# A change to a kernel

A Trainium2 kernel in raw Bass. Each change is traced through the code before it is run; then its result is given, and at the end why.

## The inputs

From the reference program:

~~~python
kernel_name = 'mk_metaformer_d1_conv_nhwc96_1182cf'
_drawn_inputs = setup_inputs
def setup_inputs(seed: int = 0):
    np.random.seed(seed)
    _w = jnp.asarray
    def _rec_inputs():
        import jax
        import jax.numpy as jnp
        _gk = jax.random.key(seed)
        x = 0.0001108 + 1 * jax.random.normal(jax.random.fold_in(_gk, 1), (32, 112, 112, 96), jnp.float32)
        return x
    x = _rec_inputs()
    def _L0_conv_setup():
        import jax, jax.numpy as jnp
        import numpy as np
        CH = 96
        key = jax.random.key(seed)
        x = jax.random.normal(key, (32, 112, 112, CH), dtype=jnp.float32)
        base = jnp.array([[1.0, 0.0, -1.0], [0.0, 1.0, 0.0], [-1.0, 0.0, 1.0]], dtype=jnp.float32)
        kernel = jnp.tile(base[:, :, None, None], (1, 1, 1, CH))
        return {'x': x, 'kernel': kernel}
    _L0_conv_all = _L0_conv_setup()
    _L0_conv_in = {k: v for k, v in _L0_conv_all.items() if k in ('kernel', )}
    del _L0_conv_all
    def _L0_ffn_setup():
        import jax, jax.numpy as jnp
        import numpy as np
        def _float_quantize(x, exp_bits, man_bits):
            bias = 2 ** (exp_bits - 1) - 1
            _, e = jnp.frexp(x)
            e = e - 1
            e = jnp.maximum(e, 1 - bias)
            scale = jnp.exp2((e - man_bits).astype(x.dtype))
            q = jnp.round(x / scale) * scale
            max_val = jnp.asarray((2.0 - 2.0 ** (-man_bits)) * 2.0 ** bias, x.dtype)
            q = jnp.where(jnp.abs(q) > max_val, jnp.sign(q) * jnp.inf, q)
            return jnp.where(x == 0, jnp.zeros_like(x), q)
        EXP_MUL, MAN_MUL = (5, 2)
        EXP_ACC, MAN_ACC = (5, 10)
        q_mul = lambda x: _float_quantize(x, EXP_MUL, MAN_MUL)
        q_acc = lambda x: _float_quantize(x, EXP_ACC, MAN_ACC)
        def _qlinear(x, W, b):
            y = q_acc(jnp.einsum('bsk,nk->bsn', q_mul(x), q_mul(W)))
            return q_acc(y + q_mul(b))
        key = jax.random.key(seed)
        ks = jax.random.split(key, 5)
        n_embd, hidden = (96, 4 * 96)
        B, S = (16, 4096)
        s_in = 1.0 / np.sqrt(n_embd)
        s_h = 1.0 / np.sqrt(hidden)
        return {'x': jax.random.normal(ks[0], (B, S, n_embd), jnp.float32), 'W1': jax.random.normal(ks[1], (hidden, n_embd), jnp.float32) * s_in, 'b1': jax.random.normal(ks[2], (hidden,), jnp.float32) * s_in, 'W2': jax.random.normal(ks[3], (n_embd, hidden), jnp.float32) * s_h, 'b2': jax.random.normal(ks[4], (n_embd,), jnp.float32) * s_h}
    _L0_ffn_all = _L0_ffn_setup()
    _L0_ffn_in = {k: v for k, v in _L0_ffn_all.items() if k in ('W1', 'b1', 'W2', 'b2', )}
    del _L0_ffn_all
    return {
        "x": x,
        "L0_conv_kernel": _L0_conv_in["kernel"],
        "L0_ffn_W1": _L0_ffn_in["W1"],
        "L0_ffn_b1": _L0_ffn_in["b1"],
        "L0_ffn_W2": _L0_ffn_in["W2"],
        "L0_ffn_b2": _L0_ffn_in["b2"],
    }
def setup_inputs(seed=0):
    import zlib
    import numpy as np
    out = dict(_drawn_inputs(seed))
    spreads = {}
    factors = {'L0_ffn_b2': 4.08}
    for name, (base, spread) in spreads.items():
        noise = np.random.default_rng([zlib.crc32(name.encode()), seed]).standard_normal(out[name].shape)
        drawn = base * np.exp(spread * noise) if base else spread * noise
        out[name] = jnp.asarray(drawn.astype(out[name].dtype))
    for name, factor in factors.items():
        out[name] = (out[name] * factor).astype(out[name].dtype)
    return out
~~~

## The kernel

This version passes the check below. Lines that stand in the diff are not repeated here, as marked.

~~~python
from contextlib import ExitStack
import concourse.bass as bass
from concourse import mybir
F32 = mybir.dt.float32
F16 = mybir.dt.float16
F8 = mybir.dt.float8e5
I16 = mybir.dt.int16
U16 = mybir.dt.uint16
ALU = mybir.AluOpType
ACT = mybir.ActivationFunctionType
TAPS = 3
# ... lines 12 to 20 stand in the diff
def metaformer(nc, x, conv_kernel, w1, b1, w2, b2, bands, out):
    B, H, W, C = x.shape
    HID = w1.shape[0]
    P = 128
    J = HID // P
# ... lines 26 to 38 stand in the diff
        def ps(name, shape):
# ... lines 40 to 49 stand in the diff
        hid = sb("hid", [P, 2, J, CW * H], F16)
        y = sb("y", [H, 2, CW, C], F16)
        w1t = sb("w1t", [C, HID], F16)
        w2t = sb("w2t", [P, J, C], F16)
        b1q = sb("b1q", [P, J], F32)
# ... lines 55 to 90 stand in the diff
        w_mm, w_copied = sem("w_mm"), sem("w_copied")
# ... lines 92 to 102 stand in the diff
        hid_mm, hid_cast, hid_biased, hid_quant = sem("hid_mm"), sem("hid_cast"), sem("hid_biased"), sem("hid_quant")
# ... lines 104 to 139 stand in the diff
                pool.affine_select(out=shift, in_=ones[0:TAPS, :], pattern=[[1, 2 * H]], compare_op=ALU.is_equal,
                                   fill=0.0, base=-(H - 2), channel_multiplier=-1).then_inc(consts, 1)
                pool.affine_select(out=eye3, in_=ones[0:TAPS, 0:TAPS], pattern=[[1, TAPS]], compare_op=ALU.is_equal,
                                   fill=0.0, base=0, channel_multiplier=-1).then_inc(consts, 1)
# ... lines 144 to 217 stand in the diff
                pe.wait_ge(prep, 2)
                for j in range(J):
                    mm = pe.matmul(hid_ps[0:C, 0, 0, P * j:P * j + P], w_16[:, C * j:C * j + C], ident[:, :],
                                   start=True, stop=True)
                mm.then_inc(w_mm, 1)
                pe.wait_ge(prep, 4)
                for j in range(J):
# ... lines 225 to 234 stand in the diff
                def to_channels(r, c, u):
                    n = 2 * (LOOP * r + c - FFN_AT) + u
# ... lines 237 to 243 stand in the diff
                    mm.then_inc(xt_mm, 1)
                def ffn1(r, c, j):
                    n = J * (LOOP * r + c - FFN_AT) + j
                    k = (J * (c - FFN_AT) + j) % 2
                    if j == 0:
                        wait(pe, xt_copied, 2 * (LOOP * r + c - FFN_AT) + 2)
                    wait(pe, hid_cast, n - 1)
                    for u in range(2):
                        mm = pe.matmul(hid_ps[:, k, u, 0:HALF * H], w1t[:, P * j:P * j + P],
                                       xt[:, c % 2, HALF * H * u:HALF * H * (u + 1)], start=True, stop=True)
                    mm.then_inc(hid_mm, 1)
                def ffn2(r, c, u):
                    n = 2 * (LOOP * r + c - FFN_AT) + u
                    if u == 0:
                        wait(pe, hid_quant, LOOP * r + c - FFN_AT + 1)
                    wait(pe, y_cast, n)
                    for w in range(HALF):
                        tok = slice((HALF * u + w) * H, (HALF * u + w + 1) * H)
                        for j in range(J):
# ... lines 263 to 307 stand in the diff
                act.wait_ge(w_mm, 1)
                nc.scalar.activation(w1t[:, :], hid_ps[0:C, 0, 0, 0:HID], ACT.Identity).then_inc(w_copied, 1)
# ... lines 310 to 320 stand in the diff
                                         ACT.Identity).then_inc(xt_copied, 1)
                def cast_hid(r, c, j):
                    k = (J * (c - FFN_AT) + j) % 2
                    wait(act, hid_mm, J * (LOOP * r + c - FFN_AT) + j + 1)
                    if j == 0:
                        wait(act, y_mm, 2 * (LOOP * r + c - FFN_AT) - 2)
                    nc.scalar.activation(hid[:, c % 2, j, :].rearrange("p (u n) -> p u n", u=2),
                                         hid_ps[:, k, :, 0:HALF * H], ACT.Identity).then_inc(hid_cast, 1)
                def cast_y(r, c, u):
                    n = 2 * (LOOP * r + c - FFN_AT) + u
                    wait(act, y_mm, n + 1)
                    wait(act, summed, n - 3)
                    nc.scalar.activation(y[:, c % 2, HALF * u:HALF * u + HALF, :],
                                         y_ps[0:H, 0:HALF * C].rearrange("p (w c) -> p w c", c=C),
                                         ACT.Identity).then_inc(y_cast, 1)
# ... lines 336 to 359 stand in the diff
                        copy_xt(r, c, 0)
                    if norm:
                        normalise(r, c - 1, 0, 2)
# ... lines 363 to 388 stand in the diff
                dve.wait_ge(w_mm, 1)
                dve.wait_ge(w2_in, 16)
                dve.tensor_copy(w_8[0:C, :], w2f, saturate=False).then_inc(prep, 1)
                dve.wait_ge(prep, 3)
# ... lines 393 to 415 stand in the diff
                    dve.tensor_scalar(hid[:, c % 2, j, :], hid[:, c % 2, j, :], b1q[:, j:j + 1], None,
                                      ALU.add).then_inc(hid_biased, 1)
                def quantise(r, c):
                    n = LOOP * r + c - FFN_AT
                    wait(dve, hid_biased, J * n + J)
# ... lines 421 to 433 stand in the diff
                    dst = y[:, c % 2, HALF * u:HALF * u + HALF, :]
# ... lines 435 to 467 stand in the diff
                        dve.scalar_tensor_tensor(out=neg_mean[:, c % 2, :], in0=stats[:, 1, :, 1], scalar=-1.0,
# ... lines 469 to 509 stand in the diff
    import numpy as np
    import concourse.bacc as bacc
    from concourse.bass_utils import run_bass_kernel_spmd
    nc = bacc.Bacc("TRN2", target_bir_lowering=False, num_devices=1,
                   dynamic_dma_scratch_size=1024)
    arrays, args = {}, []
    for name in _INS:
        a = np.ascontiguousarray(inputs[name])
# ... lines 518 to 524 stand in the diff
    return r.results[0]["out"]
~~~

## The check

Each version is built for the chip and then run in the instruction-level simulator with its race detector on. The run must end, and the outputs must be finite and agree with the reference within bounds. A version can fail by a data race, a semaphore race, a deadlock, NaN or inf, wrong values, a read of memory that it has not written, or a refusal by the build. The simulator fills memory that was never written with NaN and refuses most reads of bytes that still belong to an earlier tile.

## Change 1, to the kernel above

~~~diff
--- before.py
+++ after.py
@@ -12,9 +12,9 @@
 CW = 8
 HALF = CW // 2
 CG = 4
-LAG = 4
-CONV_FROM = LAG + 1
-BAND_RING = 4
+BAND_RING = 3
+NORM_RING = 4
+FFN_RING = 7
 EPS_C = 1e-6
 EPS_T = 1e-5
 ROUND8 = 2.0 ** 31
@@ -26,13 +26,11 @@
     CHUNKS = W // CW
     GROUPS = C // CG
     NB = TAPS * C
-    BAND = TAPS * CG * H
+    PAIRS = GROUPS // 2
+    CONV_STEPS = PAIRS
     assert W % CW == 0 and C % CG == 0 and HID % P == 0 and HALF * H <= 512 and CG * W <= 512
-    assert B % 2 == 0 and 2 * CHUNKS % 4 == 0 and GROUPS * 2 % BAND_RING == 0
-    steps = CHUNKS - CONV_FROM
-    per_step = [[] for _ in range(CHUNKS)]
-    for g in range(GROUPS):
-        per_step[CONV_FROM + g * steps // GROUPS].append(g)
+    assert B % 2 == 0 and B >= 4 and CONV_STEPS <= CHUNKS - 2
+    assert 2 * PAIRS % BAND_RING == 0 and 2 * CHUNKS % NORM_RING == 0 and 2 * CHUNKS % FFN_RING == 0
     with ExitStack() as ctx:
         def sb(name, shape, dt):
             return ctx.enter_context(nc.sbuf_tensor(name, shape, dt))
@@ -40,10 +38,11 @@
             return ctx.enter_context(nc.psum_tensor(name, shape, F32))
         def sem(name):
             return ctx.enter_context(nc.semaphore(name))
-        images = sb("images", [H, 4, W, C], F32)
-        xs = [images[:, i] for i in range(2)]
-        ln = [images[:, 2 + i] for i in range(2)]
-        band_ring = sb("band_ring", [H, BAND_RING, TAPS, CG, H], F32)
+        images = sb("images", [H, 2, W, C], F32)
+        xn = sb("xn", [H, NORM_RING, CW, C], F32)
+        xf = sb("xf", [P, FFN_RING, CW, C], F32)
+        kept_bands = sb("kept_bands", [H, PAIRS, TAPS * CG, H], F32)
+        band_ring = sb("band_ring", [H, BAND_RING, TAPS * CG, H], F32)
         centred = sb("centred", [H, CW, C], F32)
         xq = sb("xq", [H, 2, CW, C], F8)
         xt = sb("xt", [C, 2, CW * H], F16)
@@ -55,36 +54,37 @@
         b2q = sb("b2q", [H, C], F16)
         ident = sb("ident", [P, P], F16)
         stats = sb("stats", [H, 2, CW, 3], F32)
-        inv_var = sb("inv_var", [H, 2, CW], F32)
+        std = sb("std", [H, 2, CW], F32)
         rstd = sb("rstd", [H, 2, 2, CW], F32)
         neg_mean = sb("neg_mean", [H, 2, CW], F32)
-        zero = sb("zero", [P, 1], F32)
+        eps = sb("eps", [H, 2], F32)
         conv_ps = ps("conv_ps", [P, 2, 512])
         xt_ps = ps("xt_ps", [P, 512])
         hid_ps = ps("hid_ps", [P, 2, 2, 512])
         y_ps = ps("y_ps", [P, 512])
-        assert NB * H <= 3 * W * C
-        band_stage = images[:, 1:4].rearrange("p i w c -> p (i w c)")[:, 0:NB * H].rearrange("p (n h) -> p n h", h=H)
-        ring_flat = band_ring[:, :, :, :, :].rearrange("p r d c h -> p (r d c h)")
+        assert PAIRS * TAPS * CG * H <= 2 * W * C
+        band_stage = images[:, :, :, :].rearrange("p i w c -> p (i w c)")[:, 0:PAIRS * TAPS * CG * H] \
+            .rearrange("p (g n h) -> p g n h", g=PAIRS, h=H)
+        xf_flat = xf[:, :, :, :].rearrange("p r w c -> p (r w c)")
         free = [0]
         def staged(parts, n):
-            a = ring_flat[0:parts, free[0]:free[0] + n]
+            a = xf_flat[0:parts, free[0]:free[0] + n]
             free[0] += n
-            assert free[0] <= BAND_RING * BAND
+            assert free[0] <= FFN_RING * CW * C
             return a
         ones = staged(H, 2 * H)
         shift = staged(TAPS, 2 * H)
         eye3 = staged(TAPS, TAPS)
         taps_in = staged(TAPS, NB)
         taps = staged(TAPS, NB)
+        w1f = staged(P, J * C).rearrange("p (j c) -> p j c", j=J)
+        w2f = staged(C, HID)
+        w_16 = staged(P, HID).bitcast(F16)[:, 0:HID]
+        w_8 = staged(P, HID).bitcast(F8)[:, 0:HID]
+        b1_in = staged(P, J)
+        b1_8 = staged(P, J).bitcast(F8)[:, 0:J]
         b2_in = staged(H, C)
         b2_8 = staged(H, C).bitcast(F8)[:, 0:C]
-        wf = sb("w_in", [P, HID // C, C], F32)
-        w2f = wf[0:C, :, :].rearrange("p a b -> p (a b)")[:, 0:HID]
-        w_8 = sb("w_8", [P, HID], F8)
-        w_16 = sb("w_16", [P, HID], F16)
-        b1_in = sb("b1_in", [P, J], F32)
-        b1_8 = sb("b1_8", [P, J], F8)
         w1_in, w2_in, small_in, taps_sem = sem("w1_in"), sem("w2_in"), sem("small_in"), sem("taps_in")
         consts = sem("consts")
         prep = sem("prep")
@@ -92,11 +92,14 @@
         band_mm = sem("band_mm")
         band_col = [sem("band_col_dve"), sem("band_col_act")]
         bands_out = sem("bands_out")
-        x_in = [sem(f"x_in{i}") for i in range(4)]
-        x_out = [sem(f"x_out{i}") for i in range(4)]
+        xn_in = [sem(f"xn_in{i}") for i in range(NORM_RING)]
+        xf_in = [sem(f"xf_in{i}") for i in range(FFN_RING)]
+        x_out = [sem(f"x_out{i}") for i in range(FFN_RING)]
         band_in = [sem(f"band_in{i}") for i in range(BAND_RING)]
-        conv_mm, conv_added = sem("conv_mm"), sem("conv_added")
-        stats_done, var_done, inv_done = sem("stats_done"), sem("var_done"), sem("inv_done")
+        conv_mm = sem("conv_mm")
+        conv_saved = [sem("conv_saved_act"), sem("conv_saved_dve")]
+        with_conv = sem("with_conv")
+        stats_done, std_done = sem("stats_done"), sem("std_done")
         rstd_done, neg_done, normed = sem("rstd_done"), sem("neg_done"), sem("normed")
         centred_done, xq_done = sem("centred_done"), sem("xq_done")
         xt_mm, xt_copied = sem("xt_mm"), sem("xt_copied")
@@ -104,36 +107,38 @@
         y_mm, y_cast, y_biased, summed = sem("y_mm"), sem("y_cast"), sem("y_biased"), sem("summed")
         LOOP = 2 * CHUNKS
         FFN_AT = CHUNKS
-        NORM_AT = LAG - CHUNKS
-        LOOP_AT = FFN_AT + 3
+        NORM_AT = -CHUNKS - 1
+        LOOP_AT = FFN_AT + 4
+        LAST = B // 2 - 2
         TOTAL = B * CHUNKS
         def ffn_in(t):
             return 0 <= t - FFN_AT < TOTAL
         def norm_in(t):
             return 0 <= t - NORM_AT < TOTAL
         def conv_in(t):
-            return per_step[t % CHUNKS] if 0 <= t // CHUNKS < B else []
+            return [t % CHUNKS] if 0 <= t // CHUNKS < B and t % CHUNKS < CONV_STEPS else []
         def wait(eng, s, n):
             if not (isinstance(n, int) and n <= 0):
                 eng.wait_ge(s, n)
         def chunk_cols(e):
             k = e % CHUNKS
             return (e // CHUNKS) % 2, slice(CW * k, CW * k + CW)
-        def dma_count(r, e, ring=4, per=LOOP):
+        def dma_count(r, e, ring, per=LOOP):
             return (per // ring) * 16 * r + 16 * (e // ring + 1)
         def run(eng, step):
             for c in range(NORM_AT - 1, LOOP_AT):
                 step(0, c, c)
-            with eng.Fori(0, B // 2 - 1) as r:
+            with eng.Fori(0, LAST) as r:
                 for c in range(LOOP_AT, LOOP_AT + LOOP):
                     step(r, c, c)
-            last = B // 2 - 1
-            for c in range(LOOP_AT, LOOP_AT + LOOP):
-                step(last, c, LOOP * last + c)
+            for c in range(LOOP_AT, FFN_AT + TOTAL - LOOP * LAST + 4):
+                step(LAST, c, LOOP * LAST + c)
         with nc.Block() as block:
             @block.gpsimd
             def _(pool):
-                pool.memset(zero[:, :], 0.0).then_inc(consts, 1)
+                for i, v in enumerate((EPS_T, EPS_C)):
+                    op = pool.memset(eps[:, i:i + 1], v)
+                op.then_inc(consts, 1)
                 pool.memset(ones, 1.0).then_inc(consts, 1)
                 pool.memset(ident[:, :], 1.0).then_inc(consts, 1)
                 pool.wait_ge(consts, 3)
@@ -144,74 +149,70 @@
                 pool.affine_select(out=ident[:, :], in_=ident[:, :], pattern=[[1, P]], compare_op=ALU.is_equal,
                                    fill=0.0, base=0, channel_multiplier=-1).then_inc(consts, 1)
                 def step(r, c, t):
-                    if not ffn_in(t - 1):
-                        return
-                    b, cols = chunk_cols(c - 1 - FFN_AT)
-                    for u in range(2):
-                        half = slice(cols.start + HALF * u, cols.start + HALF * u + HALF)
-                        wait(pool, y_biased, 2 * (LOOP * r + c - 1 - FFN_AT) + u + 1)
-                        pool.tensor_tensor(xs[b][:, half, :], xs[b][:, half, :],
-                                           y[:, (c - 1) % 2, HALF * u:HALF * u + HALF, :],
-                                           ALU.add).then_inc(summed, 1)
+                    if ffn_in(t + 1):
+                        e = c + 1 - FFN_AT
+                        b, cols = chunk_cols(e)
+                        if e % CHUNKS == 0:
+                            for i in range(2):
+                                wait(pool, conv_saved[i], PAIRS * (2 * r + e // CHUNKS + 1))
+                        pool.wait_ge(xf_in[e % FFN_RING], dma_count(r, e, FFN_RING))
+                        x2 = xf[0:H, e % FFN_RING]
+                        pool.tensor_tensor(x2, x2, images[:, b, cols, :], ALU.add).then_inc(with_conv, 1)
+                    for u, back in ((1, 2), (0, 1)):
+                        if ffn_in(t - back):
+                            e = c - back - FFN_AT
+                            half = slice(HALF * u, HALF * u + HALF)
+                            wait(pool, y_biased, 2 * (LOOP * r + e) + u + 1)
+                            res = xf[0:H, e % FFN_RING, half, :]
+                            pool.tensor_tensor(res, res, y[:, (c - back) % 2, half, :], ALU.add).then_inc(summed, 1)
                 run(pool, step)
             @block.sync
             def _(sp):
                 sp.dma_start(taps_in.rearrange("p (d c) -> p d c", d=TAPS),
                              conv_kernel.rearrange("y x i c -> y x (i c)")).then_inc(taps_sem, 16)
-                sp.dma_start(wf[:, 0:J, :], w1.rearrange("(j p) c -> p j c", p=P)).then_inc(w1_in, 16)
+                sp.dma_start(w1f, w1.rearrange("(j p) c -> p j c", p=P)).then_inc(w1_in, 16)
                 with nc.allow_non_contiguous_dma(reason="384 biases, once"):
                     sp.dma_start(b1_in[:, :], b1.rearrange("(j p) -> p j", p=P)).then_inc(small_in, 16)
                 sp.dma_start(b2_in, b2.rearrange("(a c) -> a c", a=1).broadcast_to([H, C])).then_inc(small_in, 16)
-                sp.wait_ge(w_copied, 1)
                 sp.dma_start(w2f, w2).then_inc(w2_in, 16)
-                def load_x(r, e):
-                    b, cols = chunk_cols(e)
-                    sp.dma_start(xs[b][:, cols, :], image(x, r, e)[:, cols, :]).then_inc(x_in[e % 4], 16)
-                def image(dram, r, e):
-                    n = e // CHUNKS
-                    return dram[bass.ds(2 * r + n, 1), :, :, :].rearrange("b h w c -> (b h) w c") \
-                        if not isinstance(r, int) else dram[2 * r + n]
-                def load_bands(r, c, t):
-                    m = (c + 1) // CHUNKS
+                def chunk_of(dram, r, e):
+                    n, cols = e // CHUNKS, chunk_cols(e)[1]
+                    if isinstance(r, int):
+                        return dram[2 * r + n, :, cols, :]
+                    return dram[bass.ds(2 * r + n, 1), :, cols, :].rearrange("b h w c -> (b h) w c")
+                def step(r, c, t):
                     for g in conv_in(t + 1):
-                        n = GROUPS * m + g
-                        wait(sp, conv_mm, 2 * GROUPS * r + n - BAND_RING + 1)
+                        n = PAIRS * ((c + 1) // CHUNKS) + g
+                        wait(sp, conv_mm, 2 * (2 * PAIRS * r + n - BAND_RING) + 2)
                         sp.dma_start(band_ring[:, n % BAND_RING], bands[g]).then_inc(band_in[n % BAND_RING], 16)
-                def step(r, c, t):
-                    load_bands(r, c, t)
-                    if ffn_in(t - 2):
-                        e = c - 2 - FFN_AT
-                        b, cols = chunk_cols(e)
-                        if not norm_in(t + 1):
-                            wait(sp, x_out[e % 4], dma_count(r, e - 4))
-                        wait(sp, summed, 2 * (LOOP * r + e) + 2)
-                        sp.dma_start(image(out, r, e)[:, cols, :], xs[b][:, cols, :]).then_inc(x_out[e % 4], 16)
                     if norm_in(t + 1):
                         e = c + 1 - NORM_AT
-                        if isinstance(r, int) and LOOP * r + e - LOOP < 0:
-                            wait(sp, stats_done, e - 3)
-                        else:
-                            sp.wait_ge(x_out[e % 4], dma_count(r, e - LOOP))
-                        load_x(r, e)
-                for c in range(NORM_AT - 1, NORM_AT + 3):
+                        wait(sp, normed, LOOP * r + e - NORM_RING + 1)
+                        sp.dma_start(xn[:, e % NORM_RING], chunk_of(x, r, e)).then_inc(xn_in[e % NORM_RING], 16)
+                    if ffn_in(t + 2):
+                        e = c + 2 - FFN_AT
+                        wait(sp, x_out[e % FFN_RING], dma_count(r, e - FFN_RING, FFN_RING))
+                    if ffn_in(t - 3):
+                        e = c - 3 - FFN_AT
+                        wait(sp, summed, 2 * (LOOP * r + e) + 2)
+                        sp.dma_start(chunk_of(out, r, e), xf[0:H, e % FFN_RING]).then_inc(x_out[e % FFN_RING], 16)
+                    if ffn_in(t + 2):
+                        e = c + 2 - FFN_AT
+                        sp.dma_start(xf[0:H, e % FFN_RING], chunk_of(x, r, e)).then_inc(xf_in[e % FFN_RING], 16)
+                step(0, NORM_AT - 1, NORM_AT - 1)
+                sp.wait_ge(band_col[1], H)
+                for g in range(PAIRS):
+                    sp.dma_start(bands[g], band_stage[:, g]).then_inc(bands_out, 16)
+                sp.wait_ge(bands_out, 16 * PAIRS)
+                for c in range(NORM_AT, LOOP_AT):
                     step(0, c, c)
-                sp.wait_ge(band_col[0], H // 2)
-                sp.wait_ge(band_col[1], H // 2)
-                for g in range(GROUPS):
-                    n = TAPS * CG
-                    sp.dma_start(bands[g].rearrange("p d c h -> p (d c) h"),
-                                 band_stage[:, n * g:n * g + n, :]).then_inc(bands_out, 16)
-                sp.wait_ge(bands_out, 16 * GROUPS)
-                for c in range(NORM_AT + 3, LOOP_AT):
-                    step(0, c, c)
-                with sp.Fori(0, B // 2 - 1) as r:
+                with sp.Fori(0, LAST) as r:
                     for c in range(LOOP_AT, LOOP_AT + LOOP):
                         step(r, c, c)
-                last = B // 2 - 1
-                for c in range(LOOP_AT, LOOP_AT + LOOP):
-                    step(last, c, LOOP * last + c)
-                for j in range(4):
-                    sp.wait_ge(x_out[j], 16 * (TOTAL // 4))
+                for c in range(LOOP_AT, FFN_AT + TOTAL - LOOP * LAST + 4):
+                    step(LAST, c, LOOP * LAST + c)
+                for i in range(FFN_RING):
+                    sp.wait_ge(x_out[i], dma_count(0, TOTAL - 1 - (TOTAL - 1 - i) % FFN_RING, FFN_RING))
             @block.tensor
             def _(pe):
                 pe.wait_ge(consts, 6)
@@ -225,10 +226,11 @@
                     mm = pe.matmul(hid_ps[:, 1, 0, C * j:C * j + C], w_16[0:C, P * j:P * j + P], ident[0:C, 0:C],
                                    start=True, stop=True)
                 mm.then_inc(w_mm, 1)
-                pe.wait_ge(prep, 6)
+                pe.wait_ge(prep, 10)
                 for h in range(H):
                     if h >= 2:
-                        pe.wait_ge(band_col[h % 2], h // 2)
+                        for s in band_col:
+                            pe.wait_ge(s, h - 1)
                     pe.matmul(conv_ps[0:H, h % 2, 0:NB], shift[:, H - 1 - h:2 * H - 1 - h], taps[:, :],
                               start=True, stop=True).then_inc(band_mm, 1)
                 pe.wait_ge(w_copied, 2)
@@ -237,7 +239,7 @@
                     if u == 0:
                         wait(pe, xq_done, LOOP * r + c - FFN_AT + 1)
                     wait(pe, xt_copied, n)
-                    pe.matmul(xt_ps[:, 0:1], ident[:, :], ident[:, 0:1], start=True, stop=True)
+                    pe.matmul(xt_ps[:, 0:H], ident[:, :], ident[:, 0:H], start=True, stop=True)
                     for w in range(HALF):
                         mm = pe.matmul(xt_ps[0:C, H * w:H * w + H], xq[:, c % 2, HALF * u + w, :],
                                        ident[0:H, 0:H], start=True, stop=True)
@@ -263,45 +265,50 @@
                             mm = pe.matmul(y_ps[0:H, C * w:C * w + C], hid[:, c % 2, j, tok], w2t[:, j, :],
                                            start=(j == 0), stop=(j == J - 1))
                     mm.then_inc(y_mm, 1)
-                def conv(r, c, g):
+                def conv(r, c, pair, odd, part):
                     m = c // CHUNKS
-                    n = GROUPS * m + g
-                    if g == 0:
-                        wait(pe, normed, LOOP * r + CHUNKS * m + CHUNKS)
-                    wait(pe, conv_added, 2 * GROUPS * r + n - 1)
-                    pe.wait_ge(band_in[n % BAND_RING], dma_count(r, n, BAND_RING, 2 * GROUPS))
-                    src, ring = ln[m % 2], band_ring[:, n % BAND_RING]
-                    for i in range(CG):
+                    n = PAIRS * m + pair
+                    g = 2 * pair + odd
+                    if part == 0:
+                        if g == 0:
+                            wait(pe, normed, LOOP * r + CHUNKS * m + CHUNKS)
+                        wait(pe, conv_saved[odd], 2 * PAIRS * r + n)
+                        if odd:
+                            pe.wait_ge(band_in[n % BAND_RING], dma_count(r, n, BAND_RING, 2 * PAIRS))
+                    group = band_ring[:, n % BAND_RING] if odd else kept_bands[:, pair]
+                    for i in range(CG // 2 * part, CG // 2 * (part + 1)):
                         ch = CG * g + i
                         for dx in (1, 0, 2):
                             lo, hi = max(0, 1 - dx), min(W, W + 1 - dx)
-                            mm = pe.matmul(conv_ps[0:H, n % 2, W * i + lo:W * i + hi], ring[:, dx, i, :],
-                                           src[:, lo + dx - 1:hi + dx - 1, ch], start=(dx == 1),
+                            mm = pe.matmul(conv_ps[0:H, odd, W * i + lo:W * i + hi], group[:, CG * dx + i, :],
+                                           images[:, m % 2, lo + dx - 1:hi + dx - 1, ch], start=(dx == 1),
                                            stop=(dx == 2), skip_group_check=True)
-                    mm.then_inc(conv_mm, 1)
+                    if part == 1:
+                        mm.then_inc(conv_mm, 1)
                 def step(r, c, t):
                     now, before = ffn_in(t), ffn_in(t - 1)
-                    todo = list(conv_in(t))
+                    todo = [(pair, odd, part) for pair in conv_in(t) for odd in range(2) for part in range(2)]
                     def some_conv():
                         if todo:
-                            conv(r, c, todo.pop(0))
+                            conv(r, c, *todo.pop(0))
                     if now:
                         to_channels(r, c, 0)
                     some_conv()
                     if now:
                         to_channels(r, c, 1)
+                    some_conv()
+                    if now:
+                        ffn1(r, c, 0)
+                        ffn1(r, c, 1)
                     if before:
                         ffn2(r, c - 1, 0)
                     some_conv()
                     if now:
-                        ffn1(r, c, 0)
+                        ffn1(r, c, 2)
                     if before:
                         ffn2(r, c - 1, 1)
-                    if now:
-                        ffn1(r, c, 1)
-                    some_conv()
-                    if now:
-                        ffn1(r, c, 2)
+                    while todo:
+                        some_conv()
                 run(pe, step)
             @block.scalar
             def _(act):
@@ -310,11 +317,11 @@
                 act.wait_ge(w_mm, 2)
                 nc.scalar.activation(w2t[:, :, :], hid_ps[:, 1, 0, 0:J * C].rearrange("p (j c) -> p j c", j=J),
                                      ACT.Identity).then_inc(w_copied, 1)
-                for h in range(1, H, 2):
+                for h in range(H):
                     act.wait_ge(band_mm, h + 1)
-                    nc.scalar.activation(band_stage[:, :, h], conv_ps[0:H, 1, 0:NB],
-                                         ACT.Identity).then_inc(band_col[1], 1)
-                act.wait_ge(bands_out, 16 * GROUPS)
+                    nc.scalar.activation(band_stage[:, :, :, h], conv_ps[0:H, h % 2, NB // 2:NB]
+                                         .rearrange("p (g n) -> p g n", g=PAIRS), ACT.Identity).then_inc(band_col[1], 1)
+                act.wait_ge(bands_out, 16 * PAIRS)
                 def copy_xt(r, c, u):
                     wait(act, xt_mm, 2 * (LOOP * r + c - FFN_AT) + u + 1)
                     nc.scalar.activation(xt[:, c % 2, HALF * H * u:HALF * H * (u + 1)], xt_ps[0:C, 0:HALF * H],
@@ -336,24 +343,28 @@
                 def normalise(r, c, w0, w1_):
                     e = c - NORM_AT
                     b, cols = chunk_cols(e)
-                    m = e // CHUNKS
                     if w0 == 0:
                         wait(act, neg_done, LOOP * r + e + 1)
-                        if e % CHUNKS == 0:
-                            wait(act, conv_mm, 2 * GROUPS * r + GROUPS * (m - 1))
+                        wait(act, with_conv, LOOP * r + e - LOOP + 1)
                     for w in range(w0, w1_):
-                        op = nc.scalar.activation(ln[b][:, cols.start + w, :], xs[b][:, cols.start + w, :],
+                        op = nc.scalar.activation(images[:, b, cols.start + w, :], xn[:, e % NORM_RING, w, :],
                                                   ACT.Identity, bias=neg_mean[:, c % 2, w:w + 1],
                                                   scale=rstd[:, c % 2, 1, w:w + 1])
                     if w1_ == CW:
                         op.then_inc(normed, 1)
-                def root(r, c, t):
+                def save_conv(r, c, pair):
+                    m = c // CHUNKS
+                    wait(act, conv_mm, 2 * (2 * PAIRS * r + PAIRS * m + pair) + 1)
+                    nc.scalar.activation(images[:, m % 2, :, 2 * CG * pair:2 * CG * pair + CG],
+                                         conv_ps[0:H, 0, 0:CG * W].rearrange("p (c w) -> p w c", c=CG),
+                                         ACT.Identity).then_inc(conv_saved[0], 1)
+                def deviation(r, c):
                     k = LOOP * r + c - NORM_AT
-                    if norm_in(t - 2):
-                        wait(act, normed, k - 1)
-                    wait(act, inv_done, k + 1)
-                    nc.scalar.activation(rstd[:, c % 2], inv_var[:, :, :], ACT.Sqrt,
-                                         bias=zero[0:H, 0:1]).then_inc(rstd_done, 1)
+                    wait(act, stats_done, k + 1)
+                    for i in range(2):
+                        op = nc.scalar.activation(std[:, i, :], stats[:, i, :, 2], ACT.Sqrt,
+                                                  bias=eps[:, i:i + 1], scale=1.0 / C)
+                    op.then_inc(std_done, 1)
                 def step(r, c, t):
                     now, before, norm = ffn_in(t), ffn_in(t - 1), norm_in(t - 1)
                     if now:
@@ -363,26 +374,27 @@
                     if now:
                         copy_xt(r, c, 1)
                     if norm:
-                        normalise(r, c - 1, 2, 4)
+                        normalise(r, c - 1, 2, 5)
+                    if now:
+                        cast_hid(r, c, 0)
+                        cast_hid(r, c, 1)
+                    if ffn_in(t + 1) or norm_in(t):
+                        deviation(r, c)
                     if before:
                         cast_y(r, c - 1, 0)
-                    if now:
-                        cast_hid(r, c, 0)
+                    for pair in conv_in(t):
+                        save_conv(r, c, pair)
+                    if now:
+                        cast_hid(r, c, 2)
                     if before:
                         cast_y(r, c - 1, 1)
-                    if now:
-                        cast_hid(r, c, 1)
                     if norm:
-                        normalise(r, c - 1, 4, 8)
-                    if now:
-                        cast_hid(r, c, 2)
-                    if ffn_in(t + 1) or norm_in(t):
-                        root(r, c, t)
+                        normalise(r, c - 1, 5, 8)
                 run(act, step)
             @block.vector
             def _(dve):
                 dve.wait_ge(w1_in, 16)
-                dve.tensor_copy(w_8[:, 0:J * C], wf[:, 0:J, :].rearrange("p j c -> p (j c)"),
+                dve.tensor_copy(w_8[:, 0:J * C], w1f.rearrange("p j c -> p (j c)"),
                                 saturate=False).then_inc(prep, 1)
                 dve.wait_ge(prep, 1)
                 dve.tensor_copy(w_16[:, 0:J * C], w_8[:, 0:J * C]).then_inc(prep, 1)
@@ -393,23 +405,26 @@
                 dve.tensor_copy(w_16[0:C, :], w_8[0:C, :]).then_inc(prep, 1)
                 dve.wait_ge(taps_sem, 16)
                 dve.wait_ge(consts, 6)
-                tv = taps.rearrange("p (g d c) -> p d g c", g=GROUPS, d=TAPS)
-                ti = taps_in.rearrange("p (d g c) -> p d g c", g=GROUPS, d=TAPS)
+                tv = taps.rearrange("p (o g d c) -> p d o g c", o=2, g=PAIRS, d=TAPS)
+                ti = taps_in.rearrange("p (d g o c) -> p d o g c", g=PAIRS, o=2, d=TAPS)
                 for d in range(TAPS):
-                    if d != 1:
-                        op = dve.tensor_copy(tv[:, d], ti[:, d])
-                op.then_inc(prep, 1)
-                dve.tensor_scalar(tv[:, 1], ti[:, 1], eye3[:, 1:2], None, ALU.add).then_inc(prep, 1)
+                    for odd in range(2):
+                        if d == 1:
+                            op = dve.tensor_scalar(tv[:, d, odd], ti[:, d, odd], eye3[:, 1:2], None, ALU.add)
+                        else:
+                            op = dve.tensor_copy(tv[:, d, odd], ti[:, d, odd])
+                        op.then_inc(prep, 1)
                 dve.wait_ge(small_in, 32)
                 dve.tensor_copy(b1_8[:, :], b1_in[:, :], saturate=False).then_inc(prep, 1)
                 dve.tensor_copy(b2_8, b2_in, saturate=False).then_inc(prep, 1)
-                dve.wait_ge(prep, 8)
+                dve.wait_ge(prep, 12)
                 dve.tensor_copy(b1q[:, :], b1_8[:, :]).then_inc(prep, 1)
                 dve.tensor_copy(b2q[:, :], b2_8).then_inc(prep, 1)
-                dve.wait_ge(prep, 10)
-                for h in range(0, H, 2):
+                dve.wait_ge(prep, 14)
+                for h in range(H):
                     dve.wait_ge(band_mm, h + 1)
-                    dve.tensor_copy(band_stage[:, :, h], conv_ps[0:H, 0, 0:NB]).then_inc(band_col[0], 1)
+                    dve.tensor_copy(kept_bands[:, :, :, h], conv_ps[0:H, h % 2, 0:NB // 2]
+                                    .rearrange("p (g n) -> p g n", g=PAIRS)).then_inc(band_col[0], 1)
                 def add_bias(r, c, j):
                     n = J * (LOOP * r + c - FFN_AT) + j
                     wait(dve, hid_cast, n + 1)
@@ -421,13 +436,13 @@
                     bits = hid[:, c % 2, :, :].rearrange("p j n -> p (j n)")
                     dve.tensor_scalar(bits.bitcast(U16), bits.bitcast(I16), ROUND8, -ROUND8, ALU.add,
                                       ALU.add).then_inc(hid_quant, 1)
-                def add_conv(r, c, g):
+                def save_conv(r, c, pair):
                     m = c // CHUNKS
-                    n = GROUPS * m + g
-                    wait(dve, conv_mm, 2 * GROUPS * r + n + 1)
-                    dst = xs[m % 2][:, :, CG * g:CG * g + CG]
-                    dve.tensor_tensor(dst, conv_ps[0:H, n % 2, 0:CG * W].rearrange("p (c w) -> p w c", c=CG), dst,
-                                      ALU.add).then_inc(conv_added, 1)
+                    wait(dve, conv_mm, 2 * (2 * PAIRS * r + PAIRS * m + pair) + 2)
+                    lo = 2 * CG * pair + CG
+                    dve.tensor_copy(images[:, m % 2, :, lo:lo + CG],
+                                    conv_ps[0:H, 1, 0:CG * W].rearrange("p (c w) -> p w c", c=CG)) \
+                        .then_inc(conv_saved[1], 1)
                 def bias_y(r, c, u):
                     n = 2 * (LOOP * r + c - FFN_AT) + u
                     wait(dve, y_cast, n + 1)
@@ -435,33 +450,31 @@
                     dve.tensor_tensor(dst, dst, b2q[:, :].unsqueeze(1).broadcast_to([H, HALF, C]),
                                       ALU.add).then_inc(y_biased, 1)
                 def statistics(r, c, ffn, norm):
-                    k = LOOP * r + c - NORM_AT
+                    if norm:
+                        wait(dve, neg_done, LOOP * r + c - NORM_AT)
                     if ffn:
-                        e = c + 1 - FFN_AT
-                        if e % CHUNKS == 0:
-                            wait(dve, conv_added, 2 * GROUPS * r + GROUPS * (e // CHUNKS + 1))
+                        wait(dve, centred_done, LOOP * r + c + 1 - FFN_AT)
+                    parts = []
                     if norm:
                         e = c - NORM_AT
-                        dve.wait_ge(x_in[e % 4], dma_count(r, e))
-                    if norm:
-                        wait(dve, neg_done, k)
-                    wait(dve, centred_done, LOOP * r + c + 1 - FFN_AT if ffn else 0)
-                    parts = [(0, c + 1 - FFN_AT)] * ffn + [(1, c - NORM_AT)] * norm
-                    for i, e in parts:
-                        b, cols = chunk_cols(e)
+                        dve.wait_ge(xn_in[e % NORM_RING], dma_count(r, e, NORM_RING))
+                        parts.append((1, xn[:, e % NORM_RING]))
+                    if ffn:
+                        parts.append((0, xf[0:H, (c + 1 - FFN_AT) % FFN_RING]))
+                    for i, src in parts:
+                        if i == 0:
+                            wait(dve, with_conv, LOOP * r + c + 1 - FFN_AT + 1)
                         for w in range(0, CW, 2):
                             op = dve.bn_stats(stats[:, i, w:w + 2, :].rearrange("p w s -> p (w s)"),
-                                              xs[b][:, cols.start + w:cols.start + w + 2, :]
-                                              .rearrange("p w c -> p c w"))
+                                              src[:, w:w + 2, :].rearrange("p w c -> p c w"))
                     op.then_inc(stats_done, 1)
-                    wait(dve, stats_done, k + 1)
-                    for i in range(2):
-                        op = dve.tensor_scalar(inv_var[:, i, :], stats[:, i, :, 2], 1.0 / C, (EPS_T, EPS_C)[i],
-                                               ALU.mult, ALU.add)
-                    op.then_inc(var_done, 1)
-                    wait(dve, var_done, k + 1)
-                    dve.reciprocal(inv_var[:, :, :], inv_var[:, :, :]).then_inc(inv_done, 1)
-                def normalise(r, c, ffn, norm, more):
+                def invert(r, c, t):
+                    k = LOOP * r + c - NORM_AT
+                    if norm_in(t - 2):
+                        wait(dve, normed, k - 1)
+                    wait(dve, std_done, k + 1)
+                    dve.reciprocal(rstd[:, c % 2], std[:, :, :]).then_inc(rstd_done, 1)
+                def normalise(r, c, ffn, norm, before):
                     k = LOOP * r + c - NORM_AT
                     wait(dve, rstd_done, k + 1)
                     if norm:
@@ -469,41 +482,35 @@
                                                  in1=rstd[:, c % 2, 1, :], op0=ALU.mult, op1=ALU.mult).then_inc(neg_done, 1)
                     if ffn:
                         e = c + 1 - FFN_AT
-                        b, cols = chunk_cols(e)
                         wait(dve, xq_done, LOOP * r + e)
-                        dve.tensor_tensor(centred[:, :, :], xs[b][:, cols, :],
+                        dve.tensor_tensor(centred[:, :, :], xf[0:H, e % FFN_RING],
                                           stats[:, 0, :, 1:2].broadcast_to([H, CW, C]),
                                           ALU.subtract).then_inc(centred_done, 1)
                         wait(dve, centred_done, LOOP * r + e + 1)
-                        if more:
-                            add_bias(r, c, 1)
+                        if before:
+                            bias_y(r, c - 1, 0)
                         dve.tensor_tensor(xq[:, (c + 1) % 2], centred[:, :, :],
                                           rstd[:, c % 2, 0, :].unsqueeze(2).broadcast_to([H, CW, C]),
                                           ALU.mult, saturate=False).then_inc(xq_done, 1)
                 dve.memset(stats[:, :, :, :], 1.0).then_inc(prep, 1)
-                dve.wait_ge(prep, 11)
+                dve.wait_ge(prep, 15)
                 def step(r, c, t):
                     before, after, norm = ffn_in(t - 1), ffn_in(t + 1), norm_in(t)
-                    todo = list(conv_in(t))
                     if before:
-                        add_bias(r, c - 1, 2)
+                        for j in range(J):
+                            add_bias(r, c - 1, j)
                         quantise(r, c - 1)
-                    for g in todo[:2]:
-                        add_conv(r, c, g)
-                    if before:
-                        bias_y(r, c - 1, 0)
-                    for g in todo[2:]:
-                        add_conv(r, c, g)
                     if after or norm:
                         statistics(r, c, after, norm)
-                    if before:
-                        bias_y(r, c - 1, 1)
-                    if ffn_in(t):
-                        add_bias(r, c, 0)
+                    for pair in conv_in(t - 1):
+                        save_conv(r, c - 1, pair)
+                    if ffn_in(t - 2):
+                        bias_y(r, c - 2, 1)
                     if after or norm:
-                        normalise(r, c, after, norm, ffn_in(t))
-                    if ffn_in(t) and not after:
-                        add_bias(r, c, 1)
+                        invert(r, c, t)
+                        normalise(r, c, after, norm, before)
+                    elif before:
+                        bias_y(r, c - 1, 0)
                 run(dve, step)
 _INS = ["x", "L0_conv_kernel", "L0_ffn_W1", "L0_ffn_b1", "L0_ffn_W2", "L0_ffn_b2"]
 def kernel(**inputs):
@@ -518,7 +525,7 @@
         arrays[f"in_{name}"] = a
         args.append(nc.dram_tensor(f"in_{name}", a.shape, mybir.dt.from_np(a.dtype), kind="ExternalInput").ap())
     H, C = inputs["x"].shape[1], inputs["x"].shape[3]
-    bands = nc.dram_tensor("bands", (C // CG, H, TAPS, CG, H), F32, kind="Internal").ap()
+    bands = nc.dram_tensor("bands", (C // CG // 2, H, TAPS * CG, H), F32, kind="Internal").ap()
     out = nc.dram_tensor("out", inputs["x"].shape, F32, kind="ExternalOutput").ap()
     metaformer(nc, *args, bands, out)
     r = run_bass_kernel_spmd(nc, [arrays], core_ids=[0])
~~~

### Trace

1. Hunks in order.
 - Constants: `LAG` goes; `BAND_RING=3`, `NORM_RING=4`, `FFN_RING=7`; PAIRS=12, CONV_STEPS=12.
 - Buffers: `images` shrinks to two; `xn`, `xf`, `kept_bands` are new; weights are staged in `xf`; `std` and `eps` replace `inv_var` and `zero`.
 - Semaphores: `xn_in`, `xf_in`, `x_out[7]`, `conv_saved`, `with_conv`, `std_done`.
 - Schedule: NORM_AT=-15, LOOP_AT=18, LAST=14.
 - Pool adds the conv into `xf`, then y. SP has new loads and stores.
 - PE: band waits, a wider dummy matmul, conv in half-groups.
 - ACT: band copy, `save_conv`, `deviation`. DVE: band copy, `save_conv`, `invert`, a new order.
 - Host: a smaller `bands`.

2. Space in bytes per partition: images 86016, xn 12288, xf 21504, kept_bands 64512, band_ring 16128, centred 3072, xq 1536, xt 3584, hid 10752, y 3072, w1t 768, w2t 576, the small ones about 916. The sum is 224724. The Trainium skill's SBUF page gives 224 KiB active, 229376, and the build sets a 1024-byte scratch, leaving 228352. Some 3.6 KB remain, enough for padding of the small tensors. The old layout was about 220.5 KB. PSUM is 2+1+4+1 = 8 banks. It fits.

3. Staging: 224+224+3+288+288+288+384+384+384+3+3+96+96 = 2665 floats of 5376, so slots 0 to 3 of `xf` hold constants. The first `xf` load is at c=12, after `sp.wait_ge(bands_out, 16 * PAIRS)`. That follows `band_col[1]`=112, hence the last band matmul, which needed `band_col[0]`, which DVE raises only past `prep` 14. All staged reads are over.

4. `prep` counts: 1, 2, 3, 4 for the weights, 5 to 10 for six taps operations, 11 and 12 for the bias casts, 13 and 14 for `b1q`, `b2q`, 15 for the memset. PE waits 10 and DVE 12, 14, 15: right. `w2f` no longer shares with `w1f`, so dropping `sp.wait_ge(w_copied, 1)` costs nothing; `w_8` is rewritten after `w_mm` 1. `consts` still totals 6, with one increment for the two eps memsets; ACT sees it through `w_mm`.

5. Band copies. ACT reads `conv_ps[0:H, h % 2, NB // 2:NB]` and DVE `conv_ps[0:H, h % 2, 0:NB // 2]`, both after `band_mm` h+1. Do they meet in one bank? For h=0 both read bank 0, same quadrants, columns 0–143 and 144–287, and no semaphore separates them. The PSUM page says ScalarE-read with VectorE-read on one bank × quadrant raises a collision even at disjoint columns. That is a true hardware hazard in the printed lines. No bytes are shared and neither access writes, so it counts as a data race only if the simulator tests bank conflicts between two reads. This stays open. PE's reuse is covered: at h=2 it waits both `band_col` ≥ 1.

6. Band layout: taps are (o g d c), so columns 0–143 are even groups and 144–287 odd. `kept_bands[:, pair]` and the band_ring slot are both [H,12,H], indexed `CG * dx + i`. Matches. `band_stage` uses 16128 of 21504 floats, and ACT passes `bands_out` before writing `images`. The last kept_bands columns, h=110 and 111, precede the first conv: its `normed` 14 follows `neg_done`, issued later on the in-order DVE.

7. `images` lifetime. Image 0 normalises at ACT steps c=-14 to -1; conv at c=0..11 waits `normed` 14. A group's result overwrites only its own four channels, after both halves (`conv_mm` rises at part 1), and other groups read other channels. Pool at c=13 (e=0) waits both `conv_saved` ≥ 12. Normalising e=28 at c=14 waits `with_conv` ≥ 1, and generally e-27. Could a chunk be overwritten early? No, each waits for its own chunk.

8. `conv_mm` order is odd 0, then odd 1: ACT waits 2n+1 and DVE 2n+2. PE refills bank `odd` after `conv_saved[odd]` ≥ n. So ACT owns bank 0 and DVE bank 1 in the main loop; the setup hazard does not recur there. The band load waits 2(n-3)+2: n=3 waits 2, both halves of pair 0.

9. `xf` ring. At c=12 e=0; at c=18 e=6, with a wait of 64r; at c=19 e=7 waits 16 on slot 0, whose store was issued at c=17. The store waits `summed` 2e+2. Pool's order (e=c-2, u=1), then (e=c-1, u=0) gives 1, 2, 3…, as counted; DVE's `bias_y` order agrees. `xn` load e waits `normed` e-3, so chunk e-4 has left the slot.

10. Statistics: `stats` goes through `stats_done` to ACT, `std_done` back, reciprocal, `rstd_done`. Before the next statistics DVE has waited `std_done`, so ACT has read. `rstd[c%2]` waits `normed` k-1, covering k-2. eps index 0 is EPS_T and 1 is EPS_C, as before; reciprocal of sqrt replaces sqrt of reciprocal. With only the norm part running, stats row 0 holds 1.0, so no NaN. At the last norm step, t=432, the ffn part continues, so k has no gap.

11. Deadlock, a middle step c. PE: to_channels needs `xq` from DVE step c-1; ffn1 0 and 1 need earlier casts; ffn2(c-1,0) needs `hid_quant`, early in DVE step c. DVE statistics need Pool's `with_conv`, behind Pool step c-1, which needs DVE step c-1. ACT's deviation follows those statistics; cast_y(c-1,0) then frees DVE's `bias_y(c-1,0)`. Conv 1.0 needs DVE's `save_conv(c-1)`, placed before `invert`. ffn2(c-1,1) needs cast_y(c-1,0), already reachable. No cycle.

12. Ends. LAST=14: the tail runs c=18..73, t=410..465. The final ffn is 461, `bias_y` for u=1 comes at 463 and the store at 464. At r=13 the norm image index is at most 26+4=30; in the tail e ≤ 55 gives 28+3=31. The final wait is 16·64=1024 per slot. All outputs are written.

13. Operands: Pool touches SBUF only; DVE's two-input operations all start at partition 0; the dummy matmul writes 112 columns of one bank after `xt_copied`. Legal.

14. Weighing: steps 7 to 12 close by count. The one open fault is the unordered pair of setup reads in one bank, a bank conflict by the page but a read-read pair, which a race detector commonly lets pass. Otherwise the riskiest new access is ACT's write into `images`, closed by `wait(act, with_conv, LOOP * r + e - LOOP + 1)`. The forecast is a pass, with a bank conflict as the alternative.

Verdict before the run: it passes the check (chance of passing: 70 in 100).

### Result

The version failed with a data race.

~~~text
PsumBankConflict: PSUM bank conflict (core 0): Activation READ(conv_ps) and the earlier DVE READ(conv_ps) both use PSUM bank 0, partitions 0-31, and nothing orders them: the earlier instruction is DVE instruction #15 and engine Activation is only synchronized with DVE instructions through #10.
Prior Instruction I-12872 : DVE TensorCopy wait:S[band_mm]>=1 out=[dt.float32@kept_bands_set:[[16128, 112], [112, 144]]] in=[dt.float32@conv_ps_set:[[1024, 112], [1, 144]]]  update:S[band_col_dve]++1
Current Instruction I-9122 : ACT Activation wait:S[band_mm]>=1 out=[dt.float32@images_set:[[21504, 112], [112, 144]]] in=[dt.float32@conv_ps_set+144:[[1024, 112], [1, 144]], 0, 1, 0] func=ActivationFunctionType.Identity  update:S[band_col_act]++1
~~~

## Trying a fix

Step 5 of the trace already found this: Activation and DVE both READ(conv_ps) in bank 0 after `band_mm` >= 1, columns 144 to 287 against 0 to 143, with no order between them. The repair can supply that order, and `band_col[0]` already counts DVE's reads.

~~~diff
--- before.py
+++ after.py
@@ -320,4 +320,5 @@
                 for h in range(H):
                     act.wait_ge(band_mm, h + 1)
+                    act.wait_ge(band_col[0], h + 1)
                     nc.scalar.activation(band_stage[:, :, :, h], conv_ps[0:H, h % 2, NB // 2:NB]
                                          .rearrange("p (g n) -> p g n", g=PAIRS), ACT.Identity).then_inc(band_col[1], 1)
~~~

ACT's read for h now follows DVE's read for h. DVE's next read of that bank waits for `band_mm` h+3, whose matmul waits for both `band_col` counts at h+1, so the reverse order holds too. DVE needs no ACT count for h itself, so no cycle arises, and no space changes. In the main loop ACT keeps bank 0 and DVE bank 1. The remaining risk is a later fault hidden by this early stop. Chance of passing: 82 in 100.

The patched version passed the check.

The pass confirms that ordering ACT's read for each `h` behind DVE's removes the conflict, and shows no second fault under the check; the patched version was not run on a chip. The new wait cures the fault. It gives up the overlap of the two copies of one `h`, while DVE may still read the other bank for `h + 1` beside ACT. The change's split of the bands stays whole.

## Why change 1 failed

The deciding rule is on the Trainium skill's PSUM page: two engines may not use one bank × quadrant together, reads against reads and disjoint columns included. In the passing kernel, DVE took even `h` in bank 0 and ACT odd `h` in bank 1, so the setup copies needed no order between them.

A chip can be harmed where the two reads overlap in time: the page measured this pairing raising `PSUM_COLLISION`, with colliding reads mostly returning wrong data. This kernel on a chip: not run.

The trace in hindsight. Step 5 found the exact pair and the rule, then weakened it: "it counts as a data race only if the simulator tests bank conflicts between two reads". Step 14 then let it go as "a read-read pair, which a race detector commonly lets pass". Nothing printed supports that. The PSUM page states that ScalarE-read with VectorE-read raised the collision on 20 of 20 executes, and the run reported the pair as a bank conflict. Sharing no bytes was irrelevant, since the rule goes by bank and quadrant.

The old lines also pointed to it: `for h in range(0, H, 2)` on DVE and `for h in range(1, H, 2)` on ACT kept one bank per engine, and the change removed exactly that split. Step 14 should have forecast a failure here. The patched version needed one more wait, on a count that the change already kept. Recounted, these figures of steps 2, 3, 4 and 12 hold: 224724 bytes, 2665 staged floats, `prep` 15, and 64 stores per `xf` slot.

To carry over. When a change lets any two of TensorE, ScalarE and VectorE access PSUM, check that a semaphore orders the two accesses or that they use different banks or quadrants. Two unordered reads of disjoint columns in one bank and quadrant still conflict.
